# A change to a kernel

A Trainium2 kernel in raw Bass. Each change is traced through the code before it is run; then its result is given, and at the end why.

## The inputs

The reference program's inputs, by name, type and shape:

~~~text
x: float32 [1, 2048, 256]
ctx_1024: float32 [1, 1601, 256]
mask_Bx1xSxS2_bf0: bool [1, 1, 2048, 1601]
g_xattn: float32 [2]
g_ffn: float32 [2]
L0_xattn_wq_w: float32 [256, 256]
L0_xattn_wq_b: float32 [256]
L0_xattn_wk_w: float32 [256, 256]
L0_xattn_wk_b: float32 [256]
L0_xattn_wv_w: float32 [256, 256]
L0_xattn_wv_b: float32 [256]
L0_xattn_wo_w: float32 [256, 256]
L0_xattn_wo_b: float32 [256]
L0_xattn_ln_g: float32 [256]
L0_xattn_ln_b: float32 [256]
L0_ffn_w_gate: int32 [768, 256]
L0_ffn_w_up: int32 [768, 256]
L0_ffn_w_down: int32 [256, 768]
L1_xattn_Wq: float32 [256, 256]
L1_xattn_bq: float32 [256]
L1_xattn_Wk: float32 [256, 256]
L1_xattn_bk: float32 [256]
L1_xattn_Wv: float32 [256, 256]
L1_xattn_bv: float32 [256]
L1_xattn_Wo: float32 [256, 256]
L1_xattn_bo: float32 [256]
L1_ffn_gate_w: float32 [64, 256]
L1_ffn_gate_bias: float32 [64]
L1_ffn_Wg: float32 [64, 176, 256]
L1_ffn_Wu: float32 [64, 176, 256]
L1_ffn_Wd: float32 [64, 256, 176]
L1_ffn_Sg: float32 [352, 256]
L1_ffn_Su: float32 [352, 256]
L1_ffn_Sd: float32 [256, 352]
~~~

## The kernel

This version passes the check below. Parts that the changes do not touch are left out, as marked.

~~~python
from contextlib import ExitStack
import concourse.bass as bass
from concourse import mybir
F32 = mybir.dt.float32
F32R = mybir.dt.float32r
I32 = mybir.dt.int32
U8 = mybir.dt.uint8
U32 = mybir.dt.uint32
ACT = mybir.ActivationFunctionType
ALU = mybir.AluOpType
AX_X = mybir.AxisListType.X
P = 128
# ... lines 13 to 23 left out
BLK = 512
NB = T // BLK
HIDDEN = 768
class Steps:
    def __init__(self, eng, sem, base=0):
        self.eng, self.sem, self.base, self.n = eng, sem, base, 0
# ... lines 30 to 37 left out
    def sb(self, name, shape, dt=F32):
        return self.ctx.enter_context(self.nc.sbuf_tensor(name, shape, dt))
# ... lines 40 to 42 left out
    def sem(self, name):
        self.sems.append(self.ctx.enter_context(self.nc.semaphore(name)))
        return self.sems[-1]
# ... lines 46 to 56 left out
class Split:
    def __init__(self, c, name, shape, source, dt=F32, parts_later=False):
# ... lines 59 to 67 left out
        full = sum(rows == source[0][0] for rows, _ in source)
# ... lines 69 to 79 left out
    def high(self, eng):
        eng.wait_ge(self.loaded, 16 * len(self.source))
        copy = eng.copy if isinstance(eng, bass.BassScalarEngine) else eng.tensor_copy
        for n, (rows, chunks) in enumerate(self.parts):
            raw = self.raw[0:rows, chunks, :]
            if self.dt != F32:
                raw = raw.bitcast(F32)
                copy(raw, self.raw[0:rows, chunks, :]).then_inc(self.cast, 1)
                eng.wait_ge(self.cast, n + 1)
            copy(self.hi[0:rows, chunks, :], raw).then_inc(self.high_ready, 1)
    def low(self, eng):
        for n, (rows, chunks) in enumerate(self.parts):
            raw, hi, lo = (m[0:rows, chunks, :] for m in (self.raw, self.hi, self.lo))
            eng.wait_ge(self.high_ready, n + 1)
            eng.tensor_tensor(lo, raw if self.dt == F32 else raw.bitcast(F32), hi.bitcast(F32),
                              ALU.subtract).then_inc(self.ready, 1)
    def split(self, eng):
        self.high(eng)
        self.low(eng)
# ... lines 99 to 102 left out
class Norm:
# ... lines 104 to 131 left out
    def normalize(self, v):
# ... lines 133 to 136 left out
        for t in range(NT):
            v.tensor_scalar(XN[:, t, :], X[:, t, :], self.MV[:, t, 0:1], self.rs[:, t:t + 1],
                            ALU.subtract, ALU.mult).then_inc(self.xn_ready, 1)
    def low(self, v):
        a = self.a
        for g in range(NB * DC):
            b, j = divmod(g, DC)
            v.wait_ge(self.hi_ready, g + 1)
            v.tensor_tensor(a["xt_lo"][:, j, b * BLK:(b + 1) * BLK], a["bank"][6 + g % 2][:],
                            a["xt_hi"][:, j, b * BLK:(b + 1) * BLK].bitcast(F32), ALU.subtract).then_inc(self.lo_ready, 1)
# ... lines 147 to 149 left out
    def high(self, s):
        a = self.a
        for g in range(NB * DC):
            b, j = divmod(g, DC)
            s.wait_ge(self.xt_ps, g + 1)
            s.copy(a["xt_hi"][:, j, b * BLK:(b + 1) * BLK], a["bank"][6 + g % 2][:]).then_inc(self.hi_ready, 1)
    def tensor(self, pe):
        a = self.a
        for g in range(NB * DC):
            b, j = divmod(g, DC)
# ... lines 160 to 171 left out
class Turn:
# ... lines 173 to 177 left out
    def vector(self, v):
        a = self.a
        for g in range(NB * DC):
            b, j = divmod(g, DC)
            v.wait_ge(self.hi_ready, g + 1)
            v.tensor_tensor(a["xt_lo"][:, j, b * BLK:(b + 1) * BLK], a["bank"][6 + g % 2][:],
                            a["xt_hi"][:, j, b * BLK:(b + 1) * BLK].bitcast(F32), ALU.subtract).then_inc(self.lo_ready, 1)
    def scalar(self, s):
        a = self.a
        for g in range(NB * DC):
            b, j = divmod(g, DC)
            s.wait_ge(self.xt_ps, g + 1)
            s.copy(a["xt_hi"][:, j, b * BLK:(b + 1) * BLK], a["bank"][6 + g % 2][:]).then_inc(self.hi_ready, 1)
    def tensor(self, pe):
        a = self.a
        for g in range(NB * DC):
            b, j = divmod(g, DC)
# ... lines 195 to 212 left out
def low_part(eng, lo, raw, hi):
    return eng.tensor_tensor(lo, raw, hi.bitcast(F32), ALU.subtract)
class Moments:
# ... lines 216 to 221 left out
    def rstd(self, v, st, ts):
# ... lines 223 to 233 left out
        for _ in range(3):
# ... lines 235 to 241 left out
CH = HIDDEN // P
NK = DC * -(-SK // BLK)
# ... lines 244 to 247 left out
def front(nc, a, VA, q_raw, q_area, k_raw, k_area, q_d, k_d, QS, KS, stack_loaded):
    X, XN, bank = a["X"], a["XN"], a["bank"]
    xt_hi, xt_lo = a["xt_hi"], a["xt_lo"]
    ident, gates = a["ident"], a["gates"]
    with ExitStack() as ctx:
# ... lines 253 to 256 left out
        HH, HL = (hidden[:, n * CH * BLK:(n + 1) * CH * BLK].rearrange("p (c n) -> p c n", c=CH) for n in range(2))
        C = k.sb_before("ctx_rows", [P, KT, D + 1])
        qk_parts = k.sb("qk_parts", [P, KT * (D + 1)], F32R)
        full, hi, lo = (qk_parts[:, n * 2 * BLK:(n + 1) * 2 * BLK].rearrange("p (i n) -> p i n", i=2) for n in range(3))
        full = full.bitcast(F32)
        l0_w = k.sb("l0_weights", [P, 4 * BLK])
        WKV = l0_w[:, 0:2 * BLK].rearrange("p (c n) -> p c n", c=DC)
        WQ, WO = (l0_w[:, (2 + n) * BLK:(3 + n) * BLK].rearrange("p (c n) -> p c n", c=DC) for n in range(2))
        SG, HF = (l0_w[:, n * 2 * BLK:(n + 1) * 2 * BLK].rearrange("p (i n) -> p i n", i=2) for n in range(2))
# ... lines 266 to 277 left out
        T1, B = (early[:, 640 + n * BLK:640 + (n + 1) * BLK].rearrange("p (c n) -> p c n", c=DC) for n in range(2))
# ... lines 279 to 334 left out
        silu_ready = k.sem("f_silu_ready")
        h_ready = k.sem("f_h_ready")
        hh_ready = k.sem("f_hh_ready")
        hl_ready = k.sem("f_hl_ready")
# ... lines 339 to 352 left out
        BASE_X = {0: (0, BLK), 1: (BLK, BLK), 2: (2 * BLK, BLK), 3: (3 * BLK, SK - 3 * BLK)}
        pieces = [(D + m * P, n * BLK, min(BLK, SK - n * BLK), k_d, m) for m in range(DC) for n in range(NK // DC)]
        pieces += [(m * P, n * BLK, BLK, q_d, m) for n in range(NB) for m in range(DC)]
# ... lines 356 to 358 left out
        with nc.Block() as block:
            @block.sync
            def _(sp):
# ... lines 362 to 373 left out
                def out(n):
                    _, c0, w, dram, m = pieces[n]
# ... lines 376 to 396 left out
            def _(s):
# ... lines 398 to 415 left out
                def turn_in(g):
                    s.wait_ge(xt_ps, g + 1)
                    s.copy(XT[:, g % DC, (g // DC) * BLK:(g // DC + 1) * BLK], bank[6 + g % 2][:]).then_inc(xt_ready, 1)
                s.wait_ge(pe_step, 1)
                for i in range(DC):
                    s.copy(G[:, i, :], bank[i][:, 0:D + 1]).then_inc(small_copied, 1)
                s.wait_ge(pe_step, 2)
                s.copy(g_row[:, 0:D], bank[2][0:1, 0:D]).then_inc(small_copied, 1)
                s.wait_ge(loaded_wp, 16)
                s.copy(W_hi, W_raw).then_inc(wp_high, 1)
                s.wait_ge(pe_step, 3)
                for i in range(DC):
                    s.copy(T1[:, i, :], bank[3 + i][:, 0:D]).then_inc(small_copied, 1)
                s.copy(t1_row, bank[5][0:1, 0:D]).then_inc(small_copied, 1)
                s.wait_ge(loaded_ct, 16)
                for j in range(DC):
                    s.copy(CT_hi[:, j, :], CT_raw[:, j, :]).then_inc(ct_high, 1)
                s.wait_ge(pe_step, 5)
                s.copy(B.rearrange("p c n -> p (c n)"), bank[3][:]).then_inc(small_copied, 1)
# ... lines 435 to 437 left out
                s.copy(A0[:].rearrange("p c n -> p (c n)"), bank[4][:]).then_inc(small_copied, 1)
                s.copy(a0_row[:], bank[5][0:1, 0:D]).then_inc(small_copied, 1)
                for g in range(2, 4):
                    turn_in(g)
                def key_piece(n):
                    _, _, w, _, m = pieces[n]
# ... lines 444 to 451 left out
                    s.copy(hi[:, n % 2, 0:w], full[:, n % 2, 0:w]).then_inc(hi_ready, 1)
                def value_piece(i):
                    n = P if i < KT - 1 else LAST
                    s.wait_ge(v_ps, i + 1)
                    s.copy(VA[0:n, i, :, 0:HD], bank[KV_BANKS[i % 2]][0:n, 0:D].rearrange("p (h d) -> p h d", h=NH)).then_inc(v_ready, 1)
                def weight_high(raw, hi_part, loaded, ready, step):
                    s.wait_ge(loaded, 16)
                    s.copy(raw, raw.bitcast(I32)).then_inc(cast, 1)
                    s.wait_ge(cast, step)
                    s.copy(hi_part, raw).then_inc(ready, 1)
# ... lines 462 to 466 left out
                def high(g, b):
                    for j in range(DC):
                        s.wait_ge(turned, g + j + 1)
                        s.copy(xt_hi[:, j, b * BLK:(b + 1) * BLK], bank[6 + j][:]).then_inc(turned_high, 1)
                def unit(c):
                    s.wait_ge(gu_ready, c + 1)
                    if c >= 2:
                        s.wait_ge(h_ready, c - 1)
                    s.activation(SG[:, c % 2, :], bank[2 * (c % 2)][:], ACT.Silu, scale=1 / 127).then_inc(silu_ready, 1)
                def hidden_high(c):
                    s.wait_ge(h_ready, c + 1)
                    if c >= CH:
                        s.wait_ge(down_done, 4 * (c // CH))
                    s.copy(HH[:, c % CH, :], HF[:, c % 2, :]).then_inc(hh_ready, 1)
# ... lines 481 to 495 left out
                high(turned_for_ffn(0), 0)
                s.wait_ge(mask_read, 1)
                for b in range(NB):
                    c0 = b * CH
                    unit(c0)
                    unit(c0 + 1)
# ... lines 502 to 504 left out
                    unit(c0 + 2)
                    hidden_high(c0 + 1)
                    unit(c0 + 3)
                    hidden_high(c0 + 2)
                    if b:
                        high(turned_for_queries(b - 1), b - 1)
                    unit(c0 + 4)
                    hidden_high(c0 + 3)
                    unit(c0 + 5)
# ... lines 514 to 518 left out
                    if b + 1 < NB:
                        normalized(n1, shift_count_ffn(b + 1), b + 1)
                        high(turned_for_ffn(b + 1), b + 1)
                normalized(n2, 2 * NB, NB - 1)
                high(turned_for_queries(NB - 1), NB - 1)
# ... lines 524 to 526 left out
            def _(g):
# ... lines 528 to 540 left out
                def key_low(n):
# ... lines 542 to 545 left out
                    g.tensor_tensor(lo[:, n % 2, 0:w], full[:, n % 2, 0:w], hi[:, n % 2, 0:w].bitcast(F32),
                                    ALU.subtract).then_inc(lo_ready, 1)
# ... lines 548 to 551 left out
                def hidden_low(c):
                    g.wait_ge(hh_ready, c + 1)
                    g.tensor_tensor(HL[:, c % CH, :], HF[:, c % 2, :], HH[:, c % CH, :].bitcast(F32), ALU.subtract).then_inc(hl_ready, 1)
# ... lines 555 to 579 left out
            def _(pe):
# ... lines 581 to 589 left out
                def key_piece(n):
                    w0, c0, w, _, _ = pieces[n]
# ... lines 592 to 629 left out
                def gate_up(c):
                    b = c // CH
                    if c >= 2:
                        pe.wait_ge(h_ready, c - 1)
                    for part in range(2):
                        cols = slice(part * HIDDEN + c % CH * P, part * HIDDEN + (c % CH + 1) * P)
                        for j in range(DC):
                            last = products(pe, bank[2 * (c % 2) + part][:], (w1_hi[:, j, cols], w1_lo[:, j, cols]),
                                            (xt_hi[:, j, b * BLK:(b + 1) * BLK], xt_lo[:, j, b * BLK:(b + 1) * BLK]),
                                            start=j == 0, stop=j == DC - 1)
                    last.then_inc(gu_ready, 1)
                def down(b):
# ... lines 642 to 645 left out
                    for q in range(4):
                        tok = slice(q * P, (q + 1) * P)
                        for c in range(CH):
                            if q == 0:
                                pe.wait_ge(hl_ready, b * CH + c + 1)
                            last = products(pe, bank[4 + q // 2][:, (q % 2) * D:(q % 2 + 1) * D], (HH[:, c, tok], HL[:, c, tok]),
# ... lines 652 to 654 left out
                for s in range(KT):
                    for i, (s0, _) in enumerate(PARTS_C):
# ... lines 657 to 753 left out
            def _(v):
# ... lines 755 to 758 left out
                def low(g, b):
                    for j in range(DC):
                        v.wait_ge(turned_high, g + j + 1)
                        v.tensor_tensor(xt_lo[:, j, b * BLK:(b + 1) * BLK], bank[6 + j][:],
                                        xt_hi[:, j, b * BLK:(b + 1) * BLK].bitcast(F32), ALU.subtract).then_inc(turned_low, 1)
# ... lines 764 to 778 left out
                def out_tile(t):
                    v.wait_ge(lnb_added, t + 1)
                    do(v.scalar_tensor_tensor(Y[:, t, :], Y[:, t, :], nb_.MV[:, t, 0:1], lng[:], ALU.subtract, ALU.mult))
# ... lines 782 to 788 left out
                def mult(c):
                    v.wait_ge(silu_ready, c + 1)
                    if c >= 2:
                        v.wait_ge(hl_ready, c - 1)
                    v.tensor_tensor(HF[:, c % 2, :], SG[:, c % 2, :], bank[2 * (c % 2) + 1][:], ALU.mult).then_inc(h_ready, 1)
# ... lines 794 to 807 left out
                for t in range(NT):
                    v.tensor_scalar(XN[:, t, :], X[:, t, :], na.MV[:, t, 0:1], na.rs[:, t:t + 1],
                                    ALU.subtract, ALU.mult).then_inc(xn_ready, 1)
# ... lines 811 to 823 left out
                do(v.tensor_tensor(nan[:], nan[:], nan[:], ALU.subtract))
# ... lines 825 to 833 left out
                low(turned_for_ffn(0), 0)
                for b in range(NB):
# ... lines 836 to 849 left out
                    if b:
                        low(turned_for_queries(b - 1), b - 1)
# ... lines 852 to 863 left out
                    if more:
                        low(turned_for_ffn(b + 1), b + 1)
                ffn_out(NB - 1)
                shifts(n2, NB - 1)
                low(turned_for_queries(NB - 1), NB - 1)
# ... lines 869 to 887 left out
def l1_attention(nc, a, VA, q_d, k_d, QS, KS, stack_loaded, old_sems):
    bank, ON = a["bank"], a["XN"]
    with ExitStack() as ctx:
# ... lines 891 to 912 left out
        with nc.Block() as block:
            @block.sync
            def _(sp):
# ... lines 916 to 936 left out
            def _(pe):
                def row_max(m, half):
                    h, e = divmod(m, NE)
                    t, part = divmod(e, 2)
# ... lines 941 to 949 left out
                def scores(x):
                    h, i = divmod(x, NX)
                    c, qb = divmod(i, NB)
# ... lines 953 to 957 left out
                    pe.matmul(bank[x % SBANKS][:], KS[h % STACKS][0:n, c * P:(c + 1) * P],
                              QS[h % STACKS][0:n, qb * BLK:(qb + 1) * BLK], start=True, stop=True).then_inc(score_ready, 1)
                def values(user):
                    h, c = divmod(user, KT)
# ... lines 962 to 994 left out
            def _(s):
                for x in range(NX * NH):
                    user, qb = divmod(x, NB)
# ... lines 998 to 1000 left out
                    s.activation(PB[user % PBS][:, qb * BLK:(qb + 1) * BLK], bank[x % SBANKS][:], ACT.Exp,
                                 scale=1 / HD ** 0.5).then_inc(exp_ready, 1)
            @block.vector
            def _(v):
# ... lines 1005 to 1014 left out
                for m in range(NE * NH):
                    h, e = divmod(m, NE)
# ... lines 1017 to 1034 left out
            def _(g):
# ... lines 1036 to 1050 left out
def l1_output(nc, a, norm):
    X, bank = a["X"], a["bank"]
    with ExitStack() as ctx:
# ... lines 1054 to 1062 left out
        with nc.Block() as block:
            @block.sync
            def _(sp):
# ... lines 1066 to 1068 left out
            def _(g):
# ... lines 1070 to 1072 left out
            def _(s):
                turn.scalar(s)
            @block.tensor
            def _(pe):
# ... lines 1077 to 1091 left out
            def _(v):
# ... lines 1093 to 1103 left out
E = 64
NG = 8
GE = E // NG
TOP = 8
TOP_G = 4
INNER = 176
HALF = INNER // 2
SHARED = 2 * INNER
TILES_MAX = T * TOP // P + E
STEPS_MAX = TILES_MAX // 2 + 1
ITERS = STEPS_MAX + 7
SLOTS = TILES_MAX * P
YROWS = T * TOP + 2 * ITERS * P
WIDE = D + E
HOTS = 3
RING = 8
RAW = 4
AHEAD = RING // 2 - 2
BIG = 3e38
def route_and_share(nc, a, R, norm, dram):
    X, XN, bank = a["X"], a["XN"], a["bank"]
    with ExitStack() as ctx:
        k = Core(nc, ctx)
        GW = Split(k, "gate_w", [P, DC, E], chunks_of(a["w1gate"], D))
        w1 = Split(k, "shared_gu", [P, DC, 2 * SHARED], chunks_of(a["w1sgu"], D))
        w2 = Split(k, "shared_down", [P, 3, D], chunks_of(a["w1sdown"], SHARED))
# ... lines 1130 to 1136 stand in the diff
        SH = a["SHARED_OUT"]
        gbias = k.sb("gate_bias", [P, E])
        tri_g = k.sb("tri_groups", [P, NG * NG])
        tri = k.sb("tri_tokens", [P, P])
        ones = k.sb("ones_full", [P, P])
        tiles_of = k.sb("tile_numbers", [P, 2])
        numbers = k.sb("numbers", [P, TILES_MAX])
        codes = k.sb("choice_codes", [P, NT * TOP])
        spare = k.sb("spare_rows", [P, ITERS, 2])
        LT = k.sb("logits_t", [P, T])
        SCO = k.sb("scores", [P, NT, E])
        V = k.sb("choice", [P, NT, E])
        A1 = k.sb("route_a", [P, NT, E])
        A2 = k.sb("route_b", [P, NT, E])
        SEL = k.sb("selected", [P, NT, E])
        CUM = k.sb("selected_before", [P, NT + 1, E])
        GS = k.sb("group_score", [P, NT, NG])
        gm = k.sb("group_mask", [P, NT, NG])
        M8 = k.sb("top8", [P, NT, TOP])
        V8 = k.sb("slot8", [P, NT, TOP])
        slot = k.sb("slot_of", [P, NT, TOP], I32)
        slot_row = k.sb("slot_row", [P, NT, TOP], I32)
        slot_tile = k.sb("slot_tile", [P, NT, TOP], I32)
        row_f = k.sb("slot_row_f", [P, NT, TOP])
        tile_f = k.sb("slot_tile_f", [P, NT, TOP])
# ... lines 1162 to 1169 left out
        ACTF = k.sb("expert_active", [P, E])
        PA = k.sb("prefix_a", [P, 2, 32 + E])
        PBf = k.sb("prefix_b", [P, 2, 32 + E])
        last_rank = k.sb("last_rank", [P, 1])
        OFF = k.sb("slot_off", [P, E])
        eg = k.sb("experts_ended", [P, 5, E])
        egc = k.sb("rank_of_tile_col", [P, 5])
        pair_word = k.sb("expert_pair", [1, P], I32)
        loaded = k.sem("r_loaded")
        weights_out = k.sem("r_weights_out")
        xn_out = k.sem("r_xn_out")
        lt_ps = k.sem("r_logits_ps")
        lt_ready = k.sem("r_logits_copied")
        logits = k.sem("r_logits")
        sco_ready = k.sem("r_sco_ready")
        rw_ready = k.sem("r_weights_ready")
        cum_ready = k.sem("r_cum_ready")
        rank_ready = k.sem("r_rank_ready")
        counts_read = k.sem("r_counts_read")
        ranks_read = k.sem("r_ranks_read")
        eg_ready = k.sem("r_eg_ready")
        eg_t = k.sem("r_eg_t")
        copied = k.sem("r_copied")
        hot_ready = k.sem("r_hot_ready")
        token_ready = k.sem("r_token_ready")
# ... lines 1195 to 1201 stand in the diff
        down_done = k.sem("f_down_done")
        out_ready = k.sem("f_out_ready")
        GU_BANKS = ((0, 1), (6, 7))
        with nc.Block() as block:
            @block.sync
            def _(sp):
                GW.load(sp)
                sp.dma_start(gbias[:], a["gate_bias"].partition_broadcast(P)).then_inc(loaded, 16)
                sp.dma_start(tri_g[:], a["tri_g_d"].partition_broadcast(P)).then_inc(loaded, 16)
                sp.dma_start(tri[:], a["tri_d"]).then_inc(loaded, 16)
                sp.dma_start(tiles_of[:], a["tile_numbers_d"]).then_inc(loaded, 16)
                sp.dma_start(numbers[:], a["numbers_d"].partition_broadcast(P)).then_inc(loaded, 16)
                sp.dma_start(codes[:], a["codes_d"]).then_inc(loaded, 16)
                sp.dma_start(spare[:].rearrange("p s q -> p (s q)"), a["spare_d"]).then_inc(loaded, 16)
                w1.load(sp)
                w2.load(sp)
                sp.wait_ge(norm.xn_ready, NT)
                sp.dma_start(dram["rows"][:, 0:D].rearrange("(n p) d -> p n d", p=P), XN[:]).then_inc(xn_out, 16)
                sp.wait_ge(rw_ready, 1)
                sp.dma_start(dram["rows"][:, D:WIDE].rearrange("(n p) d -> p n d", p=P), SCO[:]).then_inc(weights_out, 16)
                sp.wait_ge(weights_out, 16)
                sp.wait_ge(xn_out, 16)
            @block.scalar
            def _(s):
                norm.root(s)
                norm.high(s)
                for b in range(NB):
                    s.wait_ge(lt_ps, b + 1)
                    s.copy(LT[0:E, b * BLK:(b + 1) * BLK], bank[b][0:E, :]).then_inc(lt_ready, 1)
                s.wait_ge(logits, 1)
                s.activation(SCO[:], a["banks"][:, 4:6, :].rearrange("p b (t e) -> p (b t) e", e=E),
                             ACT.Sigmoid).then_inc(sco_ready, 1)
# ... lines 1234 to 1245 stand in the diff
                    s.wait_ge(h_ready, n + 1)
                    if i >= 2:
                        s.wait_ge(down_done, i - 1)
                    s.copy(HH[0:m, i % 2, c, :], HF[0:m, n % 2, :]).then_inc(hh_ready, 1)
                def keep(i):
                    s.wait_ge(down_done, i + 1)
                    for q in range(4):
                        s.activation(SH[:, 4 * i + q, :], bank[4 + q // 2][:, (q % 2) * D:(q % 2 + 1) * D], ACT.Copy,
                                     scale=a["gates"][:, 3:4]).then_inc(out_ready, 1)
                for n in range(NB * NC):
                    gate_up(n)
                    if n:
                        high(n - 1)
                    if n >= 2 * NC and n % NC == 0:
                        keep(n // NC - 2)
                high(NB * NC - 1)
                for i in (NB - 2, NB - 1):
                    keep(i)
                for t in range(NT):
                    s.wait_ge(hot_ready, 2 * t + 1)
                    if t >= HOTS:
                        s.wait_ge(hot_used, t - HOTS + 1)
                    for j in range(TOP):
                        last = s.activation(OT[t % HOTS][:, j, :], OB[t % HOTS][:, j, :], ACT.Copy,
                                            scale=codes[:, t * TOP + j:t * TOP + j + 1])
                    last.then_inc(token_ready, 1)
            @block.tensor
            def _(pe):
                norm.tensor(pe)
                GW.wait(pe)
                for b in range(NB):
                    pe.wait_ge(norm.lo_ready, (b + 1) * DC)
                    toks = slice(b * BLK, (b + 1) * BLK)
                    for j in range(DC):
                        last = products(pe, bank[b][0:E, :], (GW.hi[:, j, :], GW.lo[:, j, :]),
                                        (a["xt_hi"][:, j, toks], a["xt_lo"][:, j, toks]), start=j == 0, stop=j == DC - 1)
                    last.then_inc(lt_ps, 1)
                for t in range(NT):
                    pe.wait_ge(lt_ready, t // 4 + 1)
                    last = pe.transpose(bank[4 + t // 8][:, (t % 8) * E:(t % 8 + 1) * E], LT[0:E, t * P:(t + 1) * P],
                                        a["ident"][0:E, 0:E])
                last.then_inc(logits, 1)
                for w in (w1, w2):
                    w.wait(pe)
                def gate_up(i):
                    toks = slice(i * BLK, (i + 1) * BLK)
                    for c, m in enumerate(sizes):
# ... lines 1293 to 1299 stand in the diff
                            cols = slice(part * SHARED + c * P, part * SHARED + c * P + m)
                            for j in range(DC):
                                last = products(pe, bank[GU_BANKS[c % 2][part]][0:m, :], (w1.hi[:, j, cols], w1.lo[:, j, cols]),
                                                (a["xt_hi"][:, j, toks], a["xt_lo"][:, j, toks]),
                                                start=j == 0, stop=j == DC - 1)
                        last.then_inc(gu_ready, 1)
                def down(i):
                    if i == 0:
                        pe.wait_ge(sco_ready, 1)
                    else:
                        pe.wait_ge(out_ready, 4 * i)
                    pe.wait_ge(hl_ready, (i + 1) * NC)
                    for q in range(4):
                        tok = slice(q * P, (q + 1) * P)
                        for c, m in enumerate(sizes):
                            last = products(pe, bank[4 + q // 2][:, (q % 2) * D:(q % 2 + 1) * D],
                                            (HH[0:m, i % 2, c, tok], HL[0:m, i % 2, c, tok]),
                                            (w2.hi[0:m, c, :], w2.lo[0:m, c, :]), start=c == 0, stop=c == NC - 1)
                    last.then_inc(down_done, 1)
                gate_up(0)
                gate_up(1)
# ... lines 1321 to 1327 stand in the diff
                    pe.matmul(bank[2 + h][:], ones[:], CUM[:, tiles, :].rearrange("p t e -> p (t e)"), start=False, stop=True)
                pe.matmul(bank[7][:, 0:E], ones[:], CUM[:, NT, :], start=True, stop=True).then_inc(rank_ready, 1)
                down(1)
                gate_up(3)
                down(2)
                down(3)
                pe.wait_ge(eg_ready, 1)
                pe.wait_ge(ranks_read, 1)
                for h in range(5):
                    last = pe.transpose(bank[2 + h // 3][0:1, (h % 3) * P:(h % 3 + 1) * P], egc[:, h:h + 1], a["ident"][:])
                last.then_inc(eg_t, 1)
                for t in range(NT):
                    pe.wait_ge(hot_ready, 2 * t + 2)
                    pe.wait_ge(token_ready, t + 1)
                    for j in range(TOP):
                        last = pe.matmul(bank[6][:, 0:TILES_MAX], OT[t % HOTS][:, j, :], OA[t % HOTS][:, j, :],
                                         start=t == 0 and j == 0, stop=t == NT - 1 and j == TOP - 1)
                    last.then_inc(hot_used, 1)
            @block.gpsimd
            def _(g):
                g.memset(ones[:], 1.0)
                g.memset(PA[:, :, 0:32], 0.0)
                g.memset(PBf[:, :, 0:32], 0.0)
                g.memset(CUM[:, 0, :], 0.0)
                g.memset(R["INDEX"][:], 0)
                g.memset(R["RING_OF"][:, 0:2], 0).then_inc(copied, 1)
# ... lines 1354 to 1374 stand in the diff
                norm.low(v)
                st = Steps(v, step)
# ... lines 1377 to 1386 stand in the diff
                f2 = A2[:].rearrange("p t e -> p (t e)")
                hi2, lo2, mn2 = (f2[:, 256 * n:256 * (n + 1)].rearrange("p (g m) -> p g m", m=2) for n in range(3))
# ... lines 1389 to 1394 stand in the diff
                do(v.tensor_tensor(lo2, lo2, mn2, ALU.max))
                st.inc(v.tensor_tensor(hi3, hi2[:, :, 0:1], hi2[:, :, 1:2], ALU.max))
                st.inc(v.tensor_tensor(mn2[:, :, 0:1], hi2[:, :, 0:1], hi2[:, :, 1:2], ALU.min))
                do(v.tensor_tensor(lo3, lo2[:, :, 0:1], lo2[:, :, 1:2], ALU.max))
# ... lines 1399 to 1425 stand in the diff
                do(v.tensor_tensor(SCO[:], SCO[:], SEL[:], ALU.mult))
                do(v.tensor_reduce(wsum[:], SCO[:], AX_X, ALU.add))
                do(v.tensor_scalar(wsum[:], wsum[:], 1e-20, None, ALU.add))
                do(v.reciprocal(wsum[:], wsum[:]))
                do(v.tensor_scalar(wsum[:], wsum[:], 2.5, a["gates"][:, 3:4], ALU.mult, ALU.mult))
                v.tensor_tensor(SCO[:], SCO[:], wsum[:].unsqueeze(2).to_broadcast([P, NT, E]), ALU.mult).then_inc(rw_ready, 1)
                v.wait_ge(rank_ready, 1)
                v.tensor_scalar(NSI[:], bank[7][:, 0:E], float(P - 1), None, ALU.add).then_inc(counts_read, 1)
                v.wait_ge(counts_read, 1)
                do(v.tensor_scalar(NSI[:], NSI[:], P.bit_length() - 1, None, ALU.logical_shift_right))
                do(v.tensor_scalar(ACTF[:], NSI[:], 1.0, None, ALU.min))
                st.inc(v.tensor_copy(PA[:, 0, 32:], NSI[:]))
                do(v.tensor_copy(PA[:, 1, 32:], ACTF[:]))
                src, dst = PA, PBf
                for d in (1, 2, 4, 8, 16, 32):
                    do(v.tensor_tensor(dst[:, :, 32:], src[:, :, 32:], src[:, :, 32 - d:32 + E - d], ALU.add))
                    src, dst = dst, src
                do(v.tensor_scalar(OFF[:], src[:, 0, 31:31 + E], float(-P), float(SLOTS), ALU.mult, ALU.add))
                v.tensor_tensor(A1[:], OFF[:].unsqueeze(1).to_broadcast([P, NT, E]),
                                a["banks"][:, 2:4, :].rearrange("p b (t e) -> p (b t) e", e=E), ALU.subtract).then_inc(ranks_read, 1)
                v.wait_ge(ranks_read, 1)
                do(v.tensor_tensor(A1[:], A1[:], SEL[:], ALU.mult))
# ... lines 1448 to 1458 stand in the diff
                do(v.tensor_scalar(last_rank[:], src[:, 1, 31 + E:32 + E], -1.0, None, ALU.add))
                st.inc(v.tensor_copy(eg[:, 3:5, :], eg[:, 0:2, :]))
                do(v.tensor_tensor(eg[:, 0:2, :], eg[:, 0:2, :], ACTF[:].unsqueeze(1).to_broadcast([P, 2, E]), ALU.mult))
# ... lines 1462 to 1467 stand in the diff
                for t in range(NT):
                    if t >= HOTS:
                        v.wait_ge(token_ready, t - HOTS + 1)
                        v.wait_ge(hot_used, t - HOTS + 1)
                    v.tensor_tensor(OB[t % HOTS], rows_of, row_f[:, t, :].unsqueeze(2).to_broadcast([P, TOP, P]),
                                    ALU.is_equal).then_inc(hot_ready, 1)
                    v.tensor_tensor(OA[t % HOTS], tiles, tile_f[:, t, :].unsqueeze(2).to_broadcast([P, TOP, TILES_MAX]),
                                    ALU.is_equal).then_inc(hot_ready, 1)
                st.inc(v.tensor_scalar(R["PAIRS"][:], src[0:1, 0, 31 + E:32 + E], 5.0, None, ALU.add))
                do(v.tensor_scalar(R["QUADS_BEFORE"][:], src[0:1, 1, 31 + E:32 + E], -1.0, None, ALU.add))
                st.inc(v.tensor_scalar(R["PAIRS"][:], R["PAIRS"][:], 2, None, ALU.logical_shift_right))
                do(v.tensor_scalar(R["QUADS_BEFORE"][:], R["QUADS_BEFORE"][:], RAW.bit_length() - 1, None, ALU.logical_shift_right))
                st.inc(v.tensor_scalar(R["INDEX"][:, :, 2:4], spare[:], -1.0, None, ALU.add))
                v.wait_ge(eg_t, 1)
                eot, ring_of, word, span = (R[n] for n in ("RANK_OF", "RING_OF", "WORD", "SPAN"))
                do(v.tensor_copy(eot[:], bank[2][0:1, 0:2 * P]))
                st.inc(v.tensor_copy(R["ACTIVE"][:], bank[2][0:1, 2 * P:3 * P]))
                st.inc(v.tensor_copy(R["EXPERT_OF"][:], bank[3][0:1, 0:2 * P]))
                do(v.tensor_scalar(ring_of[:, 2:], eot[:], RING - 1, None, ALU.bitwise_and))
                places = ring_of[:].rearrange("o (s q) -> o s q", q=2)
                ranks = eot[:].rearrange("o (s q) -> o s q", q=2)
                chosen = R["EXPERT_OF"][:].rearrange("o (s q) -> o s q", q=2)
                do(v.scalar_tensor_tensor(word[:], ranks[:, :, 1], float(RING), places[:, 0:P, 1], ALU.mult, ALU.add))
                for part in (places[:, 0:P, 0], places[:, 1:P + 1, 1], places[:, 1:P + 1, 0]):
                    do(v.scalar_tensor_tensor(word[:], word[:], float(RING), part, ALU.mult, ALU.add))
# ... lines 1493 to 1510 left out
def experts(nc, a, R, dram):
    bank = a["bank"]
    WORD, SPAN, PAIRS, INDEX, FIRST = (R[n] for n in ("WORD", "SPAN", "PAIRS", "INDEX", "FIRST"))
    with ExitStack() as ctx:
# ... lines 1515 to 1522 left out
        SG = k.sb("e_silu", [P, 2, INNER])
        H = k.sb("e_h", [P, 2, INNER])
        HH = k.sb("e_h_hi", [HALF, 2, 2, P], F32R)
        HL = k.sb("e_h_lo", [HALF, 2, 2, P], F32R)
# ... lines 1527 to 1540 left out
        silu_ready = k.sem("e_silu_ready")
        h_ready = k.sem("e_h_ready")
        h_turned = k.sem("e_h_turned")
        hh_ready = k.sem("e_hh_ready")
        hl_ready = k.sem("e_hl_ready")
# ... lines 1546 to 1553 left out
        with nc.Block() as block:
            @block.sync
            def _(sp):
# ... lines 1557 to 1566 left out
                before = sp.value_load(R["QUADS_BEFORE"][0:1, 0:1], min_val=TOP // RAW - 1, max_val=E // RAW - 1)
                for p in range(RAW - 1):
                    load(p, p)
                with sp.Fori(0, before) as i:
# ... lines 1571 to 1573 left out
                arrived(before, 0)
                load_ahead(RAW * before, 0)
                for p in range(1, RAW):
                    arrived(before, p)
            @block.gpsimd
            def _(g):
# ... lines 1580 to 1617 left out
            def _(pe):
# ... lines 1619 to 1627 left out
                with pe.Fori(0, pairs) as pair:
                    for half in range(2):
                        s = pair * 2 + half
                        pe.wait_ge(h_ready, s + 1)
# ... lines 1632 to 1648 left out
                        before = [word // RING ** 2 % RING, word // RING ** 3 % RING]
                        pe.wait_ge(hl_ready, s + 1)
                        pe.wait_ge(y_ready, s + 1)
                        for q in range(2):
                            for j in range(2):
                                rhs = tuple(w[:, bass.ds(before[q], 1), j, :].rearrange("p a n -> p (a n)") for w in (hi2, lo2))
                                last = products(pe, bank[4][:, q * D:(q + 1) * D], (HH[:, j, q, :], HL[:, j, q, :]), rhs,
# ... lines 1656 to 1658 left out
            def _(s):
                pairs = step_pairs(s)
                def turn_hi():
                    s.copy(XH[:].rearrange("p c q t -> p (c q t)"), bank[0][:]).then_inc(xh_ready, 1)
                def high_parts(first, past):
                    with s.If(past > first):
                        with s.Fori(first, past) as e:
                            place, raw = e % RING, e % RAW
                            s.wait_ge(raw_here, e + 1)
                            s.copy(hi1[:, bass.ds(place, 1)], raw1[:, bass.ds(raw, 1)]).then_inc(w_hi, 1)
                            s.copy(hi2[:, bass.ds(place, 1)], raw2[:, bass.ds(raw, 1)]).then_inc(w_hi, 1)
# ... lines 1670 to 1673 left out
                with s.Fori(0, pairs) as pair:
                    for half in range(2):
                        i = pair * 2 + half
                        s.wait_ge(h_turned, i + 1)
                        s.copy(HH[:].rearrange("p c q t -> p (c q t)"), bank[3][0:HALF, :]).then_inc(hh_ready, 1)
# ... lines 1679 to 1681 left out
                        for q in range(2):
                            s.wait_ge(gu_ready, 2 * i + q + 1)
                            s.activation(SG[:, q, :], bank[1 + q][:, 0:INNER], ACT.Silu).then_inc(silu_ready, 1)
# ... lines 1685 to 1688 left out
                        s.copy(Y[half][:].rearrange("p q d -> p (q d)"), bank[4][:]).then_inc(y_ready, 1)
            @block.vector
            def _(v):
                pairs = step_pairs(v)
                def turn_lo(n):
                    v.wait_ge(xh_ready, n + 1)
                    v.tensor_tensor(XL[:].rearrange("p c q t -> p (c q t)"), bank[0][:],
                                    XH[:].rearrange("p c q t -> p (c q t)").bitcast(F32), ALU.subtract).then_inc(xl_ready, 1)
# ... lines 1697 to 1701 left out
                def low_parts(first, past):
                    with v.If(past > first):
                        with v.Fori(first, past) as e:
                            place, raw = e % RING, e % RAW
                            v.wait_ge(w_hi, 2 * e + 1)
                            v.tensor_tensor(lo1[:, bass.ds(place, 1)], raw1[:, bass.ds(raw, 1)],
                                            hi1[:, bass.ds(place, 1)].bitcast(F32), ALU.subtract).then_inc(w_ready, 1)
                            v.wait_ge(w_hi, 2 * e + 2)
                            v.tensor_tensor(lo2[:, bass.ds(place, 1)], raw2[:, bass.ds(raw, 1)],
                                            hi2[:, bass.ds(place, 1)].bitcast(F32), ALU.subtract).then_inc(w_ready, 1)
# ... lines 1712 to 1714 left out
                v.memset(H[:], 0.0).then_inc(h_ready, 1)
# ... lines 1716 to 1722 left out
                with v.Fori(0, pairs) as pair:
                    for half in range(2):
                        i = pair * 2 + half
                        v.wait_ge(hh_ready, i + 1)
                        v.tensor_tensor(HL[:].rearrange("p c q t -> p (c q t)"), bank[3][0:HALF, :],
                                        HH[:].rearrange("p c q t -> p (c q t)").bitcast(F32), ALU.subtract).then_inc(hl_ready, 1)
# ... lines 1729 to 1731 left out
                        for q in range(2):
                            v.wait_ge(silu_ready, 2 * i + q + 1)
                            last = v.scalar_tensor_tensor(H[:, q, :], SG[:, q, :], weight[:, half, q:q + 1],
                                                          bank[1 + q][:, INNER:2 * INNER], ALU.mult, ALU.mult)
                        last.then_inc(h_ready, 1)
# ... lines 1737 to 1743 left out
def combine(nc, a, dram):
    X, SH = a["X"], a["SHARED_OUT"]
    with ExitStack() as ctx:
# ... lines 1747 to 1761 left out
        with nc.Block() as block:
            @block.sync
            def _(sp):
# ... lines 1765 to 1770 left out
            def _(s):
                load(s, 1)
            @block.gpsimd
            def _(g):
# ... lines 1775 to 1777 left out
            def _(v):
# ... lines 1779 to 1789 left out
def flamingo_two_layers(nc, ins, out):
    with ExitStack() as ctx:
# ... lines 1792 to 1804 left out
        dram = {"rows": nc.dram_tensor("token_rows_d", (T, WIDE), F32).ap(),
# ... lines 1806 to 1808 left out
        with ExitStack() as ctx1:
# ... lines 1810 to 1818 left out
            q_d, k_d = ([nc.dram_tensor(f"{n}_{part}", (D, w), F32).ap() for part in ("hi", "lo")]
# ... lines 1820 to 1824 left out
        R = {"RANK_OF": c.sb("rank_of_tile", [1, 2 * P], I32), "ACTIVE": c.sb("expert_of_rank", [1, P], I32),
# ... lines 1826 to 1886 left out
~~~

## The check

Each version is built for the chip and then run in the instruction-level simulator with its race detector on. The run must end, and the outputs must be finite and agree with the reference within bounds. A version can fail by a data race, a semaphore race, a deadlock, NaN or inf, wrong values, a read of memory that it has not written, or a refusal by the build. The simulator fills memory that was never written with NaN and refuses most reads of bytes that still belong to an earlier tile. The race detector takes semaphore waits and drains, with what follows from them, as order. Queue order serves between TensorE's matmuls and transposes, except in the row-tile case below; on another engine it does not order a compute instruction's write after an earlier compute instruction's read, whatever the distance. It also counts as data races, when nothing orders them, two engines on one PSUM bank and 32-partition quadrant, reads included; two matmuls from different row tiles of one tiling mode into one bank and quadrant; and two Pool instructions in which different Q7 cores both read or both write the same 16 partitions, the cores being counted from each operand's start partition. A wait on an engine's compute instruction covers its earlier compute instructions. Most reads of SBUF or PSUM bytes last written under another tensor's name are refused, padding included.

## Change 1, to the kernel above

~~~diff
--- before.py
+++ after.py
@@ -1130,7 +1130,6 @@
         sizes = [min(P, SHARED - r) for r in range(0, SHARED, P)]
         NC = len(sizes)
         SG = k.sb("shared_silu", [P, 2, BLK])
-        UPS = k.sb("shared_up", [P, 2, BLK])
         HF = k.sb("shared_h", [P, 2, BLK])
         HH = k.sb("shared_h_hi", [P, 2, NC, BLK], F32R)
         HL = k.sb("shared_h_lo", [P, 2, NC, BLK], F32R)
@@ -1195,7 +1194,7 @@
         hot_used = k.sem("r_hot_used")
         step = k.sem("r_step")
         gu_ready = k.sem("f_gu_ready")
-        up_ready = k.sem("f_up_ready")
+        silu_ready = k.sem("f_silu_ready")
         h_ready = k.sem("f_h_ready")
         hh_ready = k.sem("f_hh_ready")
         hl_ready = k.sem("f_hl_ready")
@@ -1234,12 +1233,11 @@
                 def gate_up(n):
                     i, c = divmod(n, NC)
                     m = sizes[c]
-                    gate, up = GU_BANKS[c % 2]
+                    gate, _ = GU_BANKS[c % 2]
                     s.wait_ge(gu_ready, n + 1)
                     if n >= 2:
                         s.wait_ge(h_ready, n - 1)
-                    s.activation(SG[0:m, n % 2, :], bank[gate][0:m, :], ACT.Silu).then_inc(up_ready, 1)
-                    s.copy(UPS[0:m, n % 2, :], bank[up][0:m, :]).then_inc(up_ready, 1)
+                    s.activation(SG[0:m, n % 2, :], bank[gate][0:m, :], ACT.Silu).then_inc(silu_ready, 1)
                 def high(n):
                     i, c = divmod(n, NC)
                     m = sizes[c]
@@ -1293,7 +1291,7 @@
                         n = i * NC + c
                         before = n - 2 if c < 2 and NC % 2 == 0 else n - 1 if c == 0 else n - 2
                         if before >= 0:
-                            pe.wait_ge(up_ready, 2 * before + 2)
+                            pe.wait_ge(h_ready, before + 1)
                         if i == 3 and c == 1:
                             pe.wait_ge(counts_read, 1)
                         for part in range(2):
@@ -1321,7 +1319,7 @@
                 down(0)
                 gate_up(2)
                 pe.wait_ge(cum_ready, NT)
-                pe.wait_ge(up_ready, 2 * (2 * NC + 1) + 2)
+                pe.wait_ge(h_ready, 2 * NC + 2)
                 for h in range(2):
                     tiles = slice(8 * h, 8 * h + 8)
                     pe.matmul(bank[2 + h][:], tri[:], SEL[:, tiles, :].rearrange("p t e -> p (t e)"), start=True, stop=False)
@@ -1354,21 +1352,6 @@
                 GW.split(g)
                 w1.split(g)
                 w2.split(g)
-                def low(n):
-                    i, c = divmod(n, NC)
-                    m = sizes[c]
-                    g.wait_ge(hh_ready, n + 1)
-                    g.tensor_tensor(HL[0:m, i % 2, c, :], HF[0:m, n % 2, :], HH[0:m, i % 2, c, :].bitcast(F32),
-                                    ALU.subtract).then_inc(hl_ready, 1)
-                for n in range(NB * NC):
-                    m = sizes[n % NC]
-                    g.wait_ge(up_ready, 2 * n + 2)
-                    if n >= 2:
-                        g.wait_ge(hl_ready, n - 1)
-                    g.tensor_tensor(HF[0:m, n % 2, :], SG[0:m, n % 2, :], UPS[0:m, n % 2, :], ALU.mult).then_inc(h_ready, 1)
-                    if n:
-                        low(n - 1)
-                low(NB * NC - 1)
             @block.vector
             def _(v):
                 norm.normalize(v)
@@ -1377,10 +1360,25 @@
                 def do(ins):
                     st.inc(ins)
                     st.wait()
+                def unit(n):
+                    i, c = divmod(n, NC)
+                    m = sizes[c]
+                    v.wait_ge(silu_ready, n + 1)
+                    v.tensor_tensor(HF[0:m, n % 2, :], SG[0:m, n % 2, :], bank[GU_BANKS[c % 2][1]][0:m, :],
+                                    ALU.mult).then_inc(h_ready, 1)
+                    if n and n != 9:
+                        low(n - 1)
+                def low(n):
+                    i, c = divmod(n, NC)
+                    m = sizes[c]
+                    v.wait_ge(hh_ready, n + 1)
+                    v.tensor_tensor(HL[0:m, i % 2, c, :], HF[0:m, n % 2, :], HH[0:m, i % 2, c, :].bitcast(F32),
+                                    ALU.subtract).then_inc(hl_ready, 1)
                 v.wait_ge(copied, 1)
                 v.wait_ge(loaded, 112)
                 v.wait_ge(sco_ready, 1)
                 do(v.tensor_tensor(V[:], SCO[:], gbias[:].unsqueeze(1).to_broadcast([P, NT, E]), ALU.add))
+                unit(0)
                 g4 = V[:].rearrange("p t (g m) -> p (t g) m", m=GE)
                 hi1 = A1[:].rearrange("p t e -> p (t e)")[:, 0:512].rearrange("p (g m) -> p g m", m=4)
                 lo1 = A1[:].rearrange("p t e -> p (t e)")[:, 512:1024].rearrange("p (g m) -> p g m", m=4)
@@ -1389,6 +1387,7 @@
                 hi3, lo3 = (f2[:, 768 + 128 * n:768 + 128 * (n + 1)].rearrange("p (g m) -> p g m", m=1) for n in range(2))
                 st.inc(v.tensor_tensor(hi1, g4[:, :, 0:4], g4[:, :, 4:8], ALU.max))
                 do(v.tensor_tensor(lo1, g4[:, :, 0:4], g4[:, :, 4:8], ALU.min))
+                unit(1)
                 st.inc(v.tensor_tensor(hi2, hi1[:, :, 0:2], hi1[:, :, 2:4], ALU.max))
                 st.inc(v.tensor_tensor(mn2, hi1[:, :, 0:2], hi1[:, :, 2:4], ALU.min))
                 do(v.tensor_tensor(lo2, lo1[:, :, 0:2], lo1[:, :, 2:4], ALU.max))
@@ -1399,27 +1398,35 @@
                 do(v.tensor_tensor(lo3, lo3, mn2[:, :, 0:1], ALU.max))
                 gs = GS[:].rearrange("p t g -> p (t g)").unsqueeze(2)
                 do(v.tensor_tensor(gs, hi3, lo3, ALU.add))
+                unit(2)
                 own = GS[:].unsqueeze(3).to_broadcast([P, NT, NG, NG])
                 other = GS[:].unsqueeze(2).to_broadcast([P, NT, NG, NG])
                 r1 = A1[:].rearrange("p t (g m) -> p t g m", m=NG)
                 r2 = A2[:].rearrange("p t (g m) -> p t g m", m=NG)
                 st.inc(v.tensor_tensor(r1, other, own, ALU.is_gt))
                 do(v.tensor_tensor(r2, other, own, ALU.is_equal))
+                unit(3)
                 do(v.tensor_tensor(A2[:], A2[:], tri_g[:].unsqueeze(1).to_broadcast([P, NT, NG * NG]), ALU.mult))
                 do(v.tensor_tensor(A1[:], A1[:], A2[:], ALU.add))
+                unit(4)
                 do(v.tensor_reduce(gm[:], r1, AX_X, ALU.add))
                 do(v.tensor_scalar(gm[:], gm[:], float(TOP_G), None, ALU.is_lt))
+                unit(5)
                 do(v.tensor_tensor(A1[:].rearrange("p t (g m) -> p t g m", m=GE),
                                    V[:].rearrange("p t (g m) -> p t g m", m=GE),
                                    gm[:].unsqueeze(3).to_broadcast([P, NT, NG, GE]), ALU.mult))
                 do(v.tensor_scalar(A1[:], A1[:], 0.0, None, ALU.add))
+                unit(6)
                 for t in range(NT):
                     st.inc(v.max(M8[:, t, :], A1[:, t, :]))
                 st.wait()
+                unit(7)
                 for t in range(NT):
                     st.inc(v.match_replace(A2[:, t, :], M8[:, t, :], A1[:, t, :], -BIG))
                 st.wait()
+                unit(8)
                 do(v.tensor_scalar(SEL[:], A2[:], -BIG / 2, None, ALU.is_lt))
+                low(8)
                 for t in range(NT):
                     v.tensor_tensor(CUM[:, t + 1, :], CUM[:, t, :], SEL[:, t, :], ALU.add).then_inc(cum_ready, 1)
                     v.wait_ge(cum_ready, t + 1)
@@ -1448,11 +1455,13 @@
                 for t in range(NT):
                     st.inc(v.max(V8[:, t, :], A1[:, t, :]))
                 st.wait()
+                unit(9)
                 do(v.tensor_scalar(slot[:], V8[:], -1.0, float(SLOTS), ALU.mult, ALU.add))
                 st.inc(v.tensor_scalar(slot_row[:], slot[:], P - 1, None, ALU.bitwise_and))
                 do(v.tensor_scalar(slot_tile[:], slot[:], P.bit_length() - 1, None, ALU.logical_shift_right))
                 st.inc(v.tensor_copy(row_f[:], slot_row[:]))
                 do(v.tensor_copy(tile_f[:], slot_tile[:]))
+                unit(10)
                 for h in range(2):
                     st.inc(v.tensor_scalar(eg[:, h, :], src[:, 0, 32:], tiles_of[:, h:h + 1], None, ALU.is_le))
                 st.inc(v.tensor_scalar(eg[:, 2, :], src[:, 1, 32:], tiles_of[:, 0:1], None, ALU.is_le))
@@ -1462,6 +1471,8 @@
                 do(v.tensor_reduce(egc[:], eg[:], AX_X, ALU.add))
                 do(v.tensor_scalar(egc[:, 2:5], egc[:, 2:5], float(E - 1), None, ALU.min))
                 v.tensor_scalar(egc[:, 0:2], egc[:, 0:2], last_rank[:], None, ALU.min).then_inc(eg_ready, 1)
+                unit(11)
+                low(11)
                 rows_of = numbers[:, 0:P].unsqueeze(1).to_broadcast([P, TOP, P])
                 tiles = numbers[:].unsqueeze(1).to_broadcast([P, TOP, TILES_MAX])
                 v.wait_ge(xn_out, 16)
~~~

### Trace

1. The hunks in order.
 - SBUF: `UPS` (`shared_up`) is dropped.
 - Semaphores: `up_ready` gives way to `silu_ready`.
 - Scalar `gate_up(n)`: only the Silu into `SG` remains, with `silu_ready` +1. The copy of the up bank is gone.
 - Tensor `gate_up(i)`: the bank reuse wait becomes `h_ready >= before + 1`.
 - Tensor, before the rank matmuls into banks 2, 3 and 7: the wait becomes `h_ready >= 2 * NC + 2`.
 - Pool: the `HF` and `HL` loop is removed with its waits on `up_ready`, `hl_ready` and `hh_ready`.
 - Vector: `unit(n)` and `low(n)` are defined. `unit(0)` to `unit(8)` go in before `SEL`, `low(8)` after `SEL`, `unit(9)` to `unit(11)` later, and `low(11)` at the end. `unit(9)` skips its `low`.

2. Constants. `SHARED` is 352, so `sizes` is [128, 128, 96] and `NC` is 3. Tensor calls `gate_up(0)` to `gate_up(3)` and `down(0)` to `down(3)`, and `tiles = slice(8 * h, 8 * h + 8)` for two halves gives NT = 16, so NB is 4. Units run 0 to 11, and block i owns units 3i to 3i+2.

3. Operands of the new multiply. `SG[0:m, n % 2, :]` is SBUF, `bank[GU_BANKS[c % 2][1]][0:m, :]` is PSUM, and the output `HF` is fp32 SBUF. The Trainium skill's PSUM page allows VectorE one tensor input from PSUM, and there is exactly one. All start at partition 0. Pool no longer has these operations, and never had PSUM in them. Legal. `low` is named inside `unit` before its `def`, but it is bound before `unit(0)` is called.

4. Does the up bank get rewritten too early? At n = 3, c = 0, `before` is 2: the wait is `h_ready >= 3`, so unit 2's multiply, which read bank 1, is done. At n = 4, c = 1, `before` is 2, and the earlier user of banks 6 and 7 was unit 1. At n = 5, c = 2, `before` is 3. The gate bank is covered as well, since `unit` first does `v.wait_ge(silu_ready, n + 1)`. For bank 7 before the rank matmuls, `h_ready >= 8` covers unit 7, the last block 2 user of bank 7. Closed.

5. Does unit n overwrite `HF[n % 2]` while `low(n - 2)` still reads it? The old Pool loop had `g.wait_ge(hl_ready, n - 1)` and the new code has no such wait, while Vector queue order does not order a write after an earlier read. `low(n - 2)` is issued inside `unit(n - 1)`, and between consecutive units there is at least one `do(...)` or `st.wait()`: between `unit(3)` and `unit(4)` it is `do(v.tensor_tensor(A1[:], A1[:], A2[:], ALU.add))`. A wait on that later Vector instruction covers the earlier `low`. The Scalar reader `high(n - 2)` is covered because `low(n - 2)` waited on `hh_ready`. `low(8)` is followed by many such waits before `unit(10)`. Closed.

6. `SG` reuse: Scalar at n waits `h_ready >= n - 1`, which is unit n-2 done with the same slot. `HH` and `HL` reuse: `high(6)` waits `down_done >= 1`, and `low(6)` comes after `hh_ready >= 7`. Closed.

7. Can the chain advance through the first blocks? Scalar's loop is `gate_up(n)`, then `if n: high(n - 1)`, then `keep` at n = 6 and n = 9.
 - `unit(0)`: `silu_ready >= 1` needs only Tensor's unit 0 products, which come after the logits.
 - `unit(1)` ends in `low(0)`, needing `hh_ready >= 1`: Scalar's `high(0)` follows Scalar's `gate_up(1)`. Available.
 - `unit(3)`: products of unit 3 are in Tensor's `gate_up(1)`, which waits for `h_ready >= 3`, already met. `low(2)` makes `hl_ready` 3, which frees `down(0)`.
 - `unit(6)`: Tensor, past `down(0)`, waits `h_ready >= 6`, met by `unit(5)`. `low(5)` needs `high(5)`, issued after Scalar's `gate_up(6)`. Scalar then runs `keep(0)`, which needs `down_done >= 1`; it is met.
 - `unit(8)`: Tensor's unit 8 waits `h_ready >= 7`, met by `unit(6)`. Scalar's `gate_up(8)` also needs `h_ready >= 7`. `low(7)` needs `hh_ready >= 8`, and `high(7)` follows Scalar's `gate_up(8)`. Available.
 So Vector reaches `do(v.tensor_scalar(SEL[:], ...))`.

8. Next on Vector is `low(8)`, which does `v.wait_ge(hh_ready, 9)`. Who gives the ninth increment? Each `high` gives one: `high(0)` to `high(7)` give 8, so `high(8)` is required. In Scalar's loop `high(8)` is the `high(n - 1)` of trip n = 9, behind that trip's `gate_up(9)`. The `high` outside the loop is only `high(NB * NC - 1)`, that is `high(11)`.

9. Scalar's `gate_up(9)` begins with `s.wait_ge(gu_ready, 10)`. The tenth `gu_ready` comes from unit 9, in Tensor's `gate_up(3)`. Tensor's program is `down(0)`, `gate_up(2)`, `pe.wait_ge(cum_ready, NT)`, the `h_ready` wait, the rank matmuls, `down(1)`, then `gate_up(3)`. So unit 9's products stand behind `cum_ready >= 16`.

10. Who raises `cum_ready`? `v.tensor_tensor(CUM[:, t + 1, :], ...).then_inc(cum_ready, 1)`, sixteen times, in the Vector loop directly after `low(8)`. Vector cannot reach it while it waits for `hh_ready` 9. The ring is Vector (`hh_ready` 9), Scalar (`gu_ready` 10), Tensor (`cum_ready` 16), Vector.

11. Could anything break the ring? Does another instruction add to `hh_ready`, `gu_ready` or `cum_ready`? The Scalar, Tensor and Vector regions concerned are printed, and each has the one source named. `norm.high` uses its own `hi_ready`. Pool now ends with `w2.split(g)`. the former code Vector did not wait on any `high`, so `CUM` could be computed whatever Pool waited for; moving `low(8)` into Vector's stream ahead of the `CUM` loop closed the cycle. No timing avoids it, because each engine's program order puts the wait ahead of the needed increment.

12. Later places, briefly. `unit(9)` after the V8 maxima omits `low(8)` as its condition says, `unit(10)` does `low(9)`, and `unit(11)` then `low(11)` finish the count of 12. `high(9)` needs `down_done >= 2`, from `down(1)` ahead of `gate_up(3)`. They do not matter, since they lie past the stop.

13. Weighing: steps 3 to 6 closed, with no race or illegal operand before the stop. The ring of steps 8 to 10 is met on every schedule, at `low(8)` after `SEL`. The forecast is that execution halts with Vector waiting for `hh_ready` 9, Scalar for `gu_ready` 10 and Tensor for `cum_ready` 16.

Verdict before the run: it deadlocks (chance of passing: 2 in 100).

### Result

The version deadlocked.

~~~text
DeadlockException: Deadlock detected!
simulate(): machine quiescent with 17 timeline(s) still parked — deadlock:
  core 0 I-12253: parked on SemWait { wait: SyncWait { sync_type: semaphore, id: 214, ant_name: Some("r_weights_ready"), wait_mode: sem_ge_imm, wait_value: Some(1), wait_reg: None }, receive_overhead_ns: 0 }
  core 0 I-12335: parked on SemWait { wait: SyncWait { sync_type: semaphore, id: 226, ant_name: Some("f_gu_ready"), wait_mode: sem_ge_imm, wait_value: Some(10), wait_reg: None }, receive_overhead_ns: 4 }
  core 0 I-12792: parked on SemWait { wait: SyncWait { sync_type: semaphore, id: 215, ant_name: Some("r_cum_ready"), wait_mode: sem_ge_imm, wait_value: Some(16), wait_reg: None }, receive_overhead_ns: 12 }
  core 0 I-13295: parked on SemWait { wait: SyncWait { sync_type: semaphore, id: 229, ant_name: Some("f_hh_ready"), wait_mode: sem_ge_imm, wait_value: Some(9), wait_reg: None }, receive_overhead_ns: 7 }
[cut]
~~~

## Trying a fix

Steps 8 to 10 found this. I-13295 (`f_hh_ready` 9) is Vector's `low(8)`, I-12335 (`f_gu_ready` 10) Scalar's `gate_up(9)`, I-12792 (`r_cum_ready` 16) Tensor's; I-12253 (`r_weights_ready` 1) is Sync behind Vector. The message is cut. `low(8)` must follow the `CUM` loop and precede `unit(10)`.

~~~diff
--- before.py
+++ after.py
@@ -1367,5 +1367,5 @@
                     v.tensor_tensor(HF[0:m, n % 2, :], SG[0:m, n % 2, :], bank[GU_BANKS[c % 2][1]][0:m, :],
                                     ALU.mult).then_inc(h_ready, 1)
-                    if n and n != 9:
+                    if n:
                         low(n - 1)
                 def low(n):
@@ -1427,5 +1427,4 @@
                 unit(8)
                 do(v.tensor_scalar(SEL[:], A2[:], -BIG / 2, None, ALU.is_lt))
-                low(8)
                 for t in range(NT):
                     v.tensor_tensor(CUM[:, t + 1, :], CUM[:, t, :], SEL[:, t, :], ALU.add).then_inc(cum_ready, 1)
~~~

`CUM` no longer waits on Scalar's `high(8)`, so Tensor reaches unit 9: `down(1)` needs `hl_ready` 6 and `out_ready` 4, both met. Scalar's `high(8)` then precedes the moved `low(8)` inside `unit(9)`. The twelve `low` calls stay in order, and `do` waits separate `low(8)` from `unit(10)`'s overwrite of `HF`. Unit 10 needs `counts_read`, already given. The risk is a race in the later units or left-out buffers that the deadlock hid; it looks small. Chance of passing: 88 in 100.

The patched version passed the check.

The pass confirms that the ring is gone and that the later units run in the simulator; the patched version was not run on a chip. The two hunks were tested only together. This cures the fault: `low(8)` now stands behind `unit(9)`'s multiply. Tensor's `down(2)` already came after that multiply, since it follows `gate_up(3)`, whose unit 11 products wait for `h_ready` 10. "`low(8)` must follow the `CUM` loop" holds while Scalar's and Tensor's programs stay as they are: `high(8)` itself waits only for `h_ready` 9 and `down_done` 1, neither of which needs `CUM`, but Scalar's `gate_up(9)` stands ahead of it.

## Why change 1 failed

The deciding rule comes from the code: each engine meets its waits in program order. The Trainium skill's hang-debugging page names unsatisfiable semaphore waits as a cause of kernel hangs, so a chip would hang too (not run). Before the change Pool did `low(8)`, so its wait held only Pool, and Vector went on to the `CUM` loop.

The trace in hindsight. Steps 8 to 10 decided it: the count of 8 increments against a wait for 9, then the three waits, which match the message. The result confirms the arrival in step 7 at `low(8)`, since that wait was reached. It did not test step 12's later units; the patched version runs through them, with `low(8)` now inside `unit(9)`. Steps 3 to 6 rest on printed lines, except for parts left out, among them the bodies of `Steps.inc` and `Steps.wait`, which step 5 relies on. The patched version keeps the operands and waits they name, apart from the place of `low(8)`, and met no race there in the simulator.

To carry over. When work with semaphore waits moves from one engine into another engine's stream, follow each moved wait back through its producer's program order, and on through the producers of the waits met there, and check that no step there needs something the receiving engine issues only after that wait.
